# A change to a kernel

A Trainium2 kernel in raw Bass. Each change is traced through the code before it is run; then its result is given, and at the end why.

## The inputs

From the reference program:

~~~python
kernel_name = 'mk_sandwich_d2_jaxref_r8_92eb59'
~~~

The reference program's inputs, by name, type and shape:

~~~text
L0_attn_resid: float32 [4, 512, 128]
L0_attn_W_Q: float32 [32, 128, 32]
L0_attn_W_K: float32 [32, 128, 32]
L0_attn_W_V: float32 [256, 128, 1]
L0_attn_W_O: float32 [256, 1, 128]
L0_attn_b_Q: float32 [32, 32]
L0_attn_b_K: float32 [32, 32]
L0_attn_b_V: float32 [256, 1]
L0_attn_virtual_k: float32 [16, 32, 32]
L0_attn_virtual_v: float32 [16, 256, 1]
L0_ffn_wqkv: float32 [2, 128, 1536]
L0_ffn_q_scale: float32 [2, 64]
L0_ffn_k_scale: float32 [2, 64]
L0_ffn_wo: float32 [2, 512, 128]
L0_ffn_ln_g: float32 [2, 128]
L0_ffn_ln_b: float32 [2, 128]
L0_ffn_w1: float32 [2, 128, 682]
L0_ffn_b1: float32 [2, 682]
L0_ffn_w2: float32 [2, 341, 128]
L0_ffn_b2: float32 [2, 128]
L1_attn_gamma: float32 [128]
L1_attn_beta: float32 [128]
L1_attn_Wq: float32 [128, 128]
L1_attn_Wk: float32 [128, 128]
L1_attn_Wv: float32 [128, 128]
L1_attn_Wr: float32 [128, 128]
L1_attn_u_bias: float32 [16, 8]
L1_attn_v_bias: float32 [16, 8]
L1_attn_Wo: float32 [128, 128]
L1_attn_bo: float32 [128]
L1_attn_rel_pos_emb: float32 [1251, 128]
L1_ffn_w_gate: int32 [384, 128]
L1_ffn_w_up: int32 [384, 128]
L1_ffn_w_down: int32 [128, 384]
~~~

## The kernel

This version passes the check below. Parts that the changes do not touch are left out, as marked.

~~~python
from contextlib import ExitStack
import numpy as np
import concourse.bass as bass
from concourse import mybir
ALU = mybir.AluOpType
ACT = mybir.ActivationFunctionType
AX = mybir.AxisListType
F32 = mybir.dt.float32
F32R = mybir.dt.float32r
BF16 = mybir.dt.bfloat16
I32 = mybir.dt.int32
P = 128
B, N, D = 4, 512, 128
NT = N // P
# ... lines 15 to 18 left out
GH = P // AD
# ... lines 20 to 72 left out
            with nc.Block() as block:
                @block.sync
                def _(sp):
                    sp.dma_start(X[:], d["x"].rearrange("b (t p) d -> p (b t) d", p=P)).then_inc(x_in, 16)
                    sp.dma_start(wv[:], d["a_wv"]).then_inc(w_in, 16)
                    sp.dma_start(bv[:], d["a_bv"]).then_inc(w_in, 16)
                    sp.dma_start(mask[:], d["a_mask"]).then_inc(m_in, 16)
                    sp.dma_start(own[:], d["a_own"]).then_inc(m_in, 16)
                    for b in range(B):
                        sp.dma_start(V[P - AV:P, b, NT - 1, :], d["a_vv"]).then_inc(vv_in, 16)
                    sp.wait_ge(m_in, 32)
                    sp.wait_ge(vv_in, 16 * B)
                @block.gpsimd
                def _(pool):
                    nc.gpsimd.memset(x0[:], 0.0).then_inc(zeroed, 1)
                    pool.wait_ge(stats_done, 1)
                    nc.gpsimd.tensor_tensor(rstd[:], mv[:, :, 1], c["mhalf"][:, 0:TT], ALU.pow).then_inc(pow_done, 1)
                @block.vector
                def _(v):
                    v.wait_ge(x_in, 16)
                    for t in range(TT):
                        nc.vector.bn_stats(st[:, t, :], X[:, t, :]).then_inc(stats, 1)
                    v.wait_ge(stats, TT)
                    for t in range(TT):
                        nc.vector.bn_aggr(mv[:, t, :], st[:, t, :]).then_inc(stats, 1)
                    v.wait_ge(stats, 2 * TT)
                    nc.vector.tensor_scalar(mv[:, :, 1], mv[:, :, 1], EPS, None, ALU.add).then_inc(stats_done, 1)
                    v.wait_ge(pow_done, 1)
                    for t in range(TT):
                        if t >= 2:
                            v.wait_ge(xt_done, t - 1)
                        nc.vector.tensor_scalar(xn[:, t % 2, :], X[:, t, :], mv[:, t, 0:1], rstd[:, t:t + 1],
                                                ALU.subtract, ALU.mult).then_inc(xn_done, 1)
                    v.wait_ge(w_in, 32)
                    for n in range(TT + B):
                        v.wait_ge(v_ready, n + 1)
                        if n < TT:
                            r = P - AV if n % NT == NT - 1 else P
                            nc.vector.tensor_tensor(V[0:r, n // NT, n % NT, :], ps[0:r, 4 + n % 2, 0:AH * AR], bv[0:r],
                                                    ALU.add).then_inc(v_done, 1)
                        else:
                            for h in range(GH):
                                r = slice(32 * h, 32 * h + 32)
                                cols = slice(AR * h, AR * h + AR)
                                nc.vector.tensor_tensor(
                                    V0[r, n - TT], ps[r, 4 + n % 2, 0:AH * AR].rearrange("p (g c) -> p g c", g=AG)[:, :, cols],
                                    bv[r].rearrange("p (g c) -> p g c", g=AG)[:, :, cols], ALU.add).then_inc(v_done, 1)
                @block.tensor
                def _(pe):
                    for t in range(TT):
                        pe.wait_ge(xn_done, t + 1)
                        if t >= 4:
                            pe.wait_ge(xt_used, t - 3)
                        nc.tensor.transpose(ps[:, t % 4, 0:P], xn[:, t % 2, :], c["ident"][:]).then_inc(xt_done, 1)
                    pe.wait_ge(w_in, 32)
                    pe.wait_ge(xt_used, TT)
                    pe.wait_ge(x0_done, B)
                    for n in range(TT + B):
                        if n >= 2:
                            pe.wait_ge(v_done, n - 1 if n - 2 < TT else TT + GH * (n - 1 - TT))
                        if n < TT:
                            r = P - AV if n % NT == NT - 1 else P
                            nc.tensor.matmul(ps[0:r, 4 + n % 2, 0:AH * AR], xnT[:, P * n + AV:P * n + AV + r], wv[:],
                                             start=True, stop=True).then_inc(v_ready, 1)
                        else:
                            lhs = x0[:, n - TT].rearrange("p h k -> p (h k)")
                            nc.tensor.matmul(ps[:, 4 + n % 2, 0:AH * AR], lhs, wv[:],
                                             start=True, stop=True).then_inc(v_ready, 1)
                @block.scalar
                def _(act):
                    act.wait_ge(zeroed, 1)
                    for t in range(TT):
                        act.wait_ge(xt_done, t + 1)
                        if t % NT == 0:
                            first = ps[:, t % 4, 0:AV].rearrange("p (o k) -> p o k", o=1).to_broadcast([P, GH, AV])
                            nc.scalar.copy(x0[:, t // NT, :, 0:AV], first).then_inc(x0_done, 1)
                        nc.scalar.copy(xnT[:, P * t:P * t + P], ps[:, t % 4, 0:P]).then_inc(xt_used, 1)
            clear(nc, names)
        attention_groups(nc, s, zd, sd, ps, c, d, xnT, V, V0, own, W, bias, vk, mask)
def attention_groups(nc, s, zd, sd, ps, c, d, xnT, V, V0, own, W, bias, vk, mask):
# ... lines 153 to 159 stand in the diff
    Kst = [s.sb(f"Kst{i}", [P, GH, NB, KN], F32R) for i in range(2)]
    qh = s.sb("qh", [P, NB, N], F32R)
    ql = s.sb("ql", [P, NB, N], F32R)
    kh = s.sb("kh", [P, NB, KN], F32R)
    kl = s.sb("kl", [P, NB, KN], F32R)
    rot = s.sb("rot", [P, 4, N])
    Pm = s.sb("Pm", [P, 2, NT, PITCH])
    PT = s.sb("PT", [P, SLOTS, 10, P])
    P0 = s.sb("P0", [P, 2, NT, GH * 32])
    P0T = s.sb("P0T", [P, N])
    Vm = s.sb("Vm", [P, 2, NT, GH * SW])
    V0m = s.sb("V0m", [P, 2, GH * SW])
    zs = s.sb("zs", [P, 2, N])
    tab = s.sb("tab", [P, 2, N])
    nm = s.sb("nm", [P, 2, NT])
    names = (w0, w1, pj_ready, stt_done, added, hi_done, lo_done, s_ready, nm_ready, exp_done, t_done, evd, eva, pv_done,
             tab_in, pad_done, ones_done, p0_done, p0_tr, p0_ev, vm_done, z_ready, z_ev, z0, z1, bounced) = s.sems(
        *("w0 w1 pj_ready stt_done added hi_done lo_done s_ready nm_ready exp_done t_done evd eva pv_done "
          "tab_in pad_done ones_done p0_done p0_tr p0_ev vm_done z_ready z_ev z0 z1 bounced").split())
    w_in, z_out = (w0, w1), (z0, z1)
    bounce = [[nc.dram_tensor(f"bounce{k}{m}", (2, P, KN), F32, kind="Internal").ap() for m in range(4)] for k in range(2)]
    stk = [s.sems(f"stk{k}0", f"stk{k}1") for k in range(2)]
    STK = 16 * 2 * 4
    PJ, O, SA, SC, TB = 0, 1, 2, 4, 5
    S_of = {3: 0, 2: 528, 1: 1024, 0: 1296}
    S = ps[:, SA:SC + 1, :].rearrange("p a n -> p (a n)")
    width = lambda qt: P * (qt + 1) + AV
    TBANK = [[(qt, 0) for qt in range(NT)], [(qt, 1) for qt in range(1, NT)], [(2, 2), (3, 2), (3, 3)]]
    KEYS = ((0, 4), (4, 7), (7, 9), (9, 10))
    PARTS = ((0, (1, 0)), (1, (3, 2)))
    buf = lambda st: st // 2 % 2
    filled = lambda st: STK * (st // 2 + 1)
    loaded = lambda st: 48 * (st // 4 + 1)
    with nc.Block() as block:
        @block.sync
        def _(sp):
            def weights(g):
                if g >= 2:
                    sp.wait_ge(stt_done, 8 * (2 * g - 2))
                    sp.wait_ge(lo_done, 4 * (2 * g - 2))
                k = g % 2
                sp.dma_start(W[:, k], d["a_w"][g]).then_inc(w_in[k], 16)
                sp.dma_start(bias[:, k], d["a_b"][g]).then_inc(w_in[k], 16)
                sp.dma_start(vk[:, k], d["a_vk"][g]).then_inc(w_in[k], 16)
            def stack(st, m):
                i, k = m // 2, 4 * st + m
                width_ = (N, KN)[m % 2]
                dst, halves = ((Qst, (qh, ql)), (Kst, (kh, kl)))[m % 2]
                for j, (src, made) in enumerate(zip(halves, (hi_done, lo_done))):
                    sp.wait_ge(made, k + 1)
                    sp.dma_start(bounce[st % 2][m][j, :, 0:width_], src[:, i].bitcast(F32)).then_inc(bounced, 16)
                sp.wait_ge(bounced, 32 * (k + 1))
                if st >= 2:
                    sp.wait_ge(s_ready, 2 * (U * (st - 2) + GH * (i + 1)))
                for block, j in enumerate(((0, 1, 0, 1), (0, 0, 1, 1))[m % 2]):
                    sp.dma_start(dst[st % 2][32 * block:32 * block + 32, :, i].bitcast(F32),
                                 bounce[st % 2][m][j, :, 0:width_].rearrange("(h c) n -> c h n", h=GH)).then_inc(stk[st % 2][i], 16)
            def store(bb):
                g, b = bb // B, bb % B
                sp.wait_ge(z_ev, bb + 1)
                for h in range(GH):
                    r = GH * AR * g + AR * h
                    sp.dma_start(zd[b, r:r + AR, :], zs[SW * h:SW * h + AR, bb % 2, :]).then_inc(z_out[bb % 2], 16)
                    sp.dma_start(sd[b, GH * g + h:GH * g + h + 1, :], zs[SW * h + AR:SW * h + AR + 1, bb % 2, :])\
                        .then_inc(z_out[bb % 2], 16)
            weights(0)
            sp.dma_start(tab[:], d["a_tab"]).then_inc(tab_in, 16)
            weights(1)
            for m in range(4):
                stack(0, m)
            for st in range(STEPS):
                for m in range(4):
                    if st + 1 < STEPS:
                        stack(st + 1, m)
                    if m % 2 == 0 and 2 * st + m // 2 >= 2:
                        store(2 * st + m // 2 - 2)
                if st % 2 == 0 and 1 <= st // 2 and st // 2 + 1 < AG:
                    weights(st // 2 + 1)
            for bb in range(2 * STEPS - 2, 2 * STEPS):
                store(bb)
            for k in range(2):
                sp.wait_ge(z_out[k], 16 * 2 * GH * STEPS)
        @block.gpsimd
        def _(pool):
            def add_pair(st, m):
                k = 4 * st + m
                pool.wait_ge(stt_done, 2 * k + 2)
                half = rot[:, 2 * (m % 2), :]
                nc.gpsimd.tensor_tensor(half, half, rot[:, 2 * (m % 2) + 1, :], ALU.add).then_inc(added, 1)
            def split_lo(st, m):
                k = 4 * st + m
                pool.wait_ge(hi_done, k + 1)
                hi, lo = ((qh, ql), (kh, kl))[m % 2]
                if k >= 4:
                    pool.wait_ge(bounced, 32 * (k - 3))
                ins = nc.gpsimd.tensor_tensor(lo[:, m // 2, 0:N], rot[:, 2 * (m % 2), :], hi[:, m // 2, 0:N].bitcast(F32),
                                              ALU.subtract)
                if m % 2:
                    ins = nc.gpsimd.tensor_tensor(kl[:, m // 2, N:KN], vk[:, buf(st), :], kh[:, m // 2, N:KN].bitcast(F32),
                                                  ALU.subtract)
                ins.then_inc(lo_done, 1)
            def first_keys(u):
                bb, h = u // GH, u % GH
                pool.wait_ge(exp_done, 4 * u + 4)
                if h == 0 and bb >= 2:
                    pool.wait_ge(p0_tr, bb - 1)
                nc.gpsimd.tensor_copy(P0[:, bb % 2, :, 32 * h:32 * h + AV], Pm[:, u % 2, :, 0:AV]).then_inc(p0_done, 1)
            for j, pad in enumerate((P0, Vm, V0m)):
                nc.gpsimd.memset(pad[:], 0.0).then_inc(pad_done, 1)
                pool.wait_ge(pad_done, j + 1)
            for m in range(4):
                add_pair(0, m)
                split_lo(0, m)
            for k in range(UNITS):
                st = k // U + 1
                if k % 2 == 1 and st < STEPS:
                    add_pair(st, k % U // 2)
                first_keys(k)
                if k % 2 == 1 and st < STEPS:
                    split_lo(st, k % U // 2)
        @block.tensor
        def _(pe):
            def project(st, n):
                k = 8 * st + n
                b = NB * (st % 2) + n // 4
                if k >= 1:
                    pe.wait_ge(stt_done, k)
                if st % 2 == 0 and n == 0:
                    pe.wait_ge(w_in[buf(st)], loaded(st))
                nc.tensor.matmul(ps[:, PJ, :], W[:, buf(st), n % 4, :], xnT[:, b * N:(b + 1) * N], start=True, stop=True)\
                    .then_inc(pj_ready, 1)
            def scores(u, part):
                st = u // U
                q, k = Qst[st % 2], Kst[st % 2]
                i, h = u % U // GH, u % GH
                if h == 0 and part == 0:
                    pe.wait_ge(stk[st % 2][i], filled(st))
                if u >= 1:
                    pe.wait_ge(nm_ready, 4 * (u - 1) + 2 + 2 * part)
                todo = (((1, ((0, 272),)), (0, ((0, 144),))), ((3, ((0, 512), (512, 16))), (2, ((0, 400),))))[part]
                for qt, pieces in todo:
                    for at, w in pieces:
                        lo = S_of[qt] + at
                        ins = nc.tensor.matmul(S[:, lo:lo + w], q[:, h, i, P * qt:P * qt + P], k[:, h, i, at:at + w],
                                               start=True, stop=True)
                ins.then_inc(s_ready, 1)
            def transposes(u, k):
                if k == 1:
                    pe.wait_ge(exp_done, 4 * u + 4)
                    if u >= 1:
                        pe.wait_ge(evd, u)
                elif u >= 1:
                    pe.wait_ge(eva, 2 * u - (1 if k == 2 else 0))
                if k == 0 and u >= GH and u % GH == 0:
                    pe.wait_ge(p0_ev, u // GH)
                for j, (qt, kt) in enumerate(TBANK[k]):
                    at = AV + P * kt
                    ins = nc.tensor.transpose(ps[:, TB + k, P * j:P * j + P], Pm[:, u % 2, qt, at:at + P], c["ident"][:])
                ins.then_inc(t_done, 1)
            def first_transposes(bb):
                pe.wait_ge(p0_done, GH * (bb + 1))
                pe.wait_ge(eva, 2 * GH * (bb + 1))
# ... lines 322 to 340 stand in the diff
                nc.tensor.matmul(ps[:, O, :], V0m[:, bb % 2, :], P0T[:], start=False, stop=True, skip_group_check=True)\
                    .then_inc(z_ready, 1)
            for n in range(8):
                project(0, n)
            pe.wait_ge(ones_done, 4)
            for k in range(UNITS + 4):
                if k < UNITS:
                    scores(k, 0)
                if k >= GH and k % GH == 1:
                    first_transposes(k // GH - 1)
                if k < UNITS:
                    if k // U + 1 < STEPS:
                        project(k // U + 1, k % U)
                    scores(k, 1)
# ... lines 355 to 365 stand in the diff
                k = 8 * st + n
                v.wait_ge(pj_ready, k + 1)
                if k >= 4:
                    v.wait_ge(lo_done, (k - 4) // 2 + 1)
                nc.vector.scalar_tensor_tensor(rot[:, n % 4, :], ps[:, PJ, :], bias[:, buf(st), n % 4:n % 4 + 1], tab[:, n % 2, :],
                                               ALU.add, ALU.mult).then_inc(stt_done, 1)
            def maxima(u, part):
                if part == 0 and u >= 2:
                    v.wait_ge(t_done, 3 * (u - 1))
                    v.wait_ge(p0_done, u - 1)
                v.wait_ge(s_ready, 2 * u + part + 1)
                for qt in PARTS[part][1]:
                    w = width(qt)
                    nc.vector.tensor_tensor_reduce(
                        out=Pm[:, u % 2, qt, 0:w], in0=S[:, S_of[qt]:S_of[qt] + w], in1=mask[:, N + AV - w:N + AV],
                        scale=-SCALE, scalar=-BIG, op0=ALU.add, op1=ALU.min, accum_out=nm[:, u % 2, qt:qt + 1]).then_inc(nm_ready, 1)
# ... lines 382 to 388 stand in the diff
                v.wait_ge(p0_tr, bb + 1)
                if bb >= 1:
                    v.wait_ge(z_ready, bb)
                nc.vector.tensor_copy(P0T[:], ps[:, TB, :]).then_inc(p0_ev, 1)
            def group_values(bb):
                g, b = bb // B, bb % B
                if bb >= 2:
                    v.wait_ge(z_ready, bb - 1)
                nc.vector.tensor_copy(
                    Vm[:, bb % 2].rearrange("p t (h x) -> p t h x", h=GH)[:, :, :, 0:AR],
                    V[:, b, :, g * GH * AR:(g + 1) * GH * AR].rearrange("p t (h r) -> p t h r", h=GH)).then_inc(vm_done, 1)
                nc.vector.tensor_tensor(V0m[:, bb % 2, :].rearrange("p (h x) -> p h x", h=GH)[:, :, 0:AR],
                                        V0[:, b, g, :].rearrange("p (o r) -> p o r", o=1).to_broadcast([P, GH, AR]),
                                        own[:].rearrange("p (h o) -> p h o", o=1).to_broadcast([P, GH, AR]),
                                        ALU.mult).then_inc(vm_done, 1)
            def outputs(bb):
                v.wait_ge(z_ready, bb + 1)
                if bb >= 2:
                    v.wait_ge(z_out[bb % 2], 16 * 2 * GH * (bb // 2))
                nc.vector.tensor_copy(zs[:, bb % 2, :], ps[:, O, :]).then_inc(z_ev, 1)
            v.wait_ge(tab_in, 16)
            v.wait_ge(w_in[0], 48)
            for n in range(8):
                rotate_half(0, n)
            v.wait_ge(pad_done, 3)
            for k in range(2):
                nc.vector.memset(Vm[:, k].rearrange("p t (h x) -> p t h x", h=GH)[:, :, :, AR:AR + 1], 1.0).then_inc(ones_done, 1)
                nc.vector.tensor_copy(V0m[:, k].rearrange("p (h x) -> p h x", h=GH)[:, :, AR], own[:]).then_inc(ones_done, 1)
            for k in range(UNITS + 5):
                if k < UNITS:
                    maxima(k, 0)
                if k >= GH and k % GH == 1:
                    first_evacuate(k // GH - 1)
                if k < UNITS:
                    if k // U + 1 < STEPS:
                        rotate_half(k // U + 1, k % U)
                    maxima(k, 1)
                    if k % GH == 2:
                        group_values(k // GH)
                if 1 <= k <= UNITS:
                    evacuate(k - 1)
                if k >= 8 and k % GH == 0:
                    outputs(k // GH - 2)
        @block.scalar
        def _(act):
            def split_hi(st, m):
                k = 4 * st + m
                act.wait_ge(added, k + 1)
                if k >= 4:
                    act.wait_ge(bounced, 32 * (k - 3))
                hi = (qh, kh)[m % 2]
                if m % 2:
                    if st % 2 == 0:
                        act.wait_ge(w_in[buf(st)], loaded(st))
                    nc.scalar.copy(kh[:, m // 2, N:KN], vk[:, buf(st), :])
                nc.scalar.copy(hi[:, m // 2, 0:N], rot[:, 2 * (m % 2), :]).then_inc(hi_done, 1)
            def exps(u):
                for part, tiles in PARTS:
                    act.wait_ge(nm_ready, 4 * u + 2 * part + 2)
                    for qt in tiles:
                        row = Pm[:, u % 2, qt, 0:width(qt)]
                        nc.scalar.activation(row, row, ACT.Exp, scale=-1.0, bias=nm[:, u % 2, qt:qt + 1]).then_inc(exp_done, 1)
            def evacuate(u):
# ... lines 452 to 458 stand in the diff
                split_hi(0, m)
            for k in range(UNITS + 1):
                if k < UNITS:
                    exps(k)
                if k >= 1:
                    evacuate(k - 1)
                if k % 2 == 1 and k < UNITS and k // U + 1 < STEPS:
                    split_hi(k // U + 1, k % U // 2)
    clear(nc, [*names, *stk[0], *stk[1]])
def rope_tables():
    freq = (np.float32(10000.0) ** (np.arange(AD // 2, dtype=np.float32) / np.float32(AD / 2))).astype(np.float32)
    freq = np.concatenate([freq, freq])
    ang = (np.arange(N, dtype=np.float32)[:, None] / freq[None, :]).astype(np.float32)
    sign = np.where(np.arange(AD) < AD // 2, -1.0, 1.0)
    cos, sin = np.cos(ang).T, np.sin(ang).T * sign[:, None]
    t = np.stack([cos, sin], axis=1)
    return np.tile(t, (GH, 1, 1)).astype(np.float32)
def by_group(w):
    w = w.reshape(AG, GH, w.shape[1], w.shape[2]).transpose(0, 2, 1, 3)
    return w.reshape(AG, w.shape[1], -1)
def swap(w):
    return np.roll(w, w.shape[-1] // 2, axis=-1)
def arrays_of(i):
    a = {"x": i["L0_attn_resid"]}
    wq, wk, bq, bk = i["L0_attn_W_Q"], i["L0_attn_W_K"], i["L0_attn_b_Q"], i["L0_attn_b_K"]
    a["a_w"] = np.stack([by_group(w) for w in (wq, swap(wq), wk, swap(wk))], axis=2)
    a["a_b"] = np.stack([by_group(b[:, None, :])[:, 0] for b in (bq, swap(bq), bk, swap(bk))], axis=2)
    a["a_vk"] = by_group(i["L0_attn_virtual_k"].transpose(1, 0, 2)).reshape(AG, AV, P).transpose(0, 2, 1)
    a["a_vv"] = i["L0_attn_virtual_v"].reshape(AV, AH * AR)
    a["a_wv"] = i["L0_attn_W_V"].reshape(AH * AR, D).T
    a["a_bv"] = np.broadcast_to(i["L0_attn_b_V"].reshape(1, AH * AR), (P, AH * AR))
    a["a_wo"] = i["L0_attn_W_O"].reshape(2, P, D).transpose(1, 0, 2)
    a["a_sel"] = np.repeat(np.eye(AH, dtype=np.float32), AR, axis=1).reshape(AH, 2, P)
    a["a_tab"] = rope_tables()
    a["a_own"] = np.repeat(np.eye(GH, dtype=np.float32), AD, axis=0)
    a["ident"] = np.eye(P, dtype=np.float32)
    kk = np.arange(P)
    a["a_mask"] = np.concatenate([np.zeros((P, N + AV - P)), np.where(kk[None, :] > kk[:, None], BIG, 0.0)], axis=1).astype(np.float32)
    return a
def output_and_residual(nc, X, zd, sd, ps, c, d):
    with ExitStack() as ctx:
        s = Store(nc, ctx, "o")
        wo = s.sb("wo", [P, 2, D])
        sel = s.sb("sel", [AH, 2, P])
        z = s.sb("z", [P, B, 2, N])
        sums = s.sb("sums", [AH, B, N])
        nrm = Norm(s, "on")
        names = w_in, z_in, s_in, r_done, r_ready, z_done, y_done, link_, pow_, var_ = s.sems(
            *"w_in z_in s_in r_done r_ready z_done y_done link pow var".split())
        with nc.Block() as block:
            @block.sync
            def _(sp):
                sp.dma_start(sums[:], sd.rearrange("b h n -> h b n")).then_inc(s_in, 16)
                sp.dma_start(sel[:], d["a_sel"]).then_inc(w_in, 16)
                for b in range(B):
                    sp.dma_start(z[:, b], zd[b].rearrange("(j p) n -> p j n", p=P)).then_inc(z_in, 16)
                sp.dma_start(wo[:], d["a_wo"]).then_inc(w_in, 16)
                sp.wait_ge(w_in, 32)
            @block.tensor
            def _(pe):
                def spread(b):
                    pe.wait_ge(r_done, b + 1)
                    for j in range(2):
                        if b >= 1:
                            pe.wait_ge(z_done, 2 * b - 1 + j)
                        nc.tensor.matmul(ps[:, 1 + j, :], sel[:, j, :], sums[:, b, :], start=True, stop=True)\
                            .then_inc(r_ready, 1)
                pe.wait_ge(w_in, 32)
                spread(0)
                for b in range(B):
                    if b + 1 < B:
                        spread(b + 1)
                    pe.wait_ge(z_done, 2 * b + 2)
                    if b >= 2:
                        pe.wait_ge(var_, 2 * (b - 2) + 2)
                    for t in range(NT):
                        for j in range(2):
                            ins = nc.tensor.matmul(ps[:, 3 + b % 2, P * t:P * t + P], z[:, b, j, P * t:P * t + P], wo[:, j, :],
                                                   start=(j == 0), stop=(j == 1))
                    ins.then_inc(y_done, 1)
# ... lines 539 to 593 left out
def local_layers(nc, X, ps, c, d):
    with ExitStack() as ctx:
# ... lines 596 to 650 left out
        PT = s.sb("PT", [P, 2, 4, P])
# ... lines 652 to 661 left out
        names = (xb_ready, pe_zero, sh_copy, sh_dma, tr, hT_done, hn_done, qkv_ready, qk_ev, v_ev, sq_done, sq_used, cs_done, added, ss_done, rr_done,
                 rot_done, qkT_ready, qT_ev, kT_ev, s_ready, sm_done, exp_done, pt_ready, pt_ev, pv_done, on_done,
                 oT_ready, oT_ev, y_ready, y_used, up_ready, ug_done, gelu_done, ua_done, h_done, hT2_ready, hT2_ev,
                 y2_ready, y2_used, link_, var_, pow_) = s.sems(
            *("xb_ready pe_zero sh_copy sh_dma tr hT_done hn_done qkv_ready qk_ev v_ev sq_done sq_used cs_done added ss_done rr_done rot_done "
              "qkT_ready qT_ev kT_ev s_ready sm_done exp_done pt_ready pt_ev pv_done on_done oT_ready oT_ev y_ready "
# ... lines 668 to 674 left out
        with nc.Fori(0, B) as b:
            with nc.Block() as block:
# ... lines 677 to 716 left out
                def _(act):
                    for l in range(FL):
                        act.wait_ge(tr, 2 * l + 1)
                        nc.scalar.copy(hT[:], ps[:, 0, :]).then_inc(hT_done, 1)
                        for t in range(NT + 2):
                            if t < NT:
# ... lines 723 to 732 left out
                                if l and t == 0:
                                    act.wait_ge(pv_done, UL * l)
# ... lines 735 to 784 left out
                def _(pe):
# ... lines 786 to 789 left out
                    for l in range(FL):
# ... lines 791 to 836 left out
                        def values(k):
                            u = UL * l + k
                            t, hp = k // HP, k % HP
                            T = NT * l + t
                            pe.wait_ge(pt_ev, u + 1)
                            if hp == 0 and T >= 2:
                                pe.wait_ge(on_done, T - 1)
                            for j in range(2):
                                h = 2 * hp + j
                                kts = [0, 1] if t else [1]
                                for i in kts:
                                    ins = nc.tensor.matmul(ps[:, 5 + T % 2, FD * h:FD * h + FD], PT[:, u % 2, 2 * j + i, :],
                                                           Vb[:, t - 1 + i, FD * h:FD * h + FD], start=(i == kts[0]), stop=(i == 1))
                            ins.then_inc(pv_done, 1)
# ... lines 851 to 865 left out
                        for k in range(UL + 2):
# ... lines 867 to 870 left out
                            if k >= 2:
                                values(k - 2)
# ... lines 873 to 907 left out
                def _(v):
# ... lines 909 to 916 left out
                    for l in range(FL):
# ... lines 918 to 962 left out
                        def p_evac(k):
                            u = UL * l + k
                            v.wait_ge(pt_ready, u + 1)
                            if u >= 2:
                                v.wait_ge(pv_done, u - 1)
                            nc.vector.tensor_copy(PT[:, u % 2].rearrange("p j n -> p (j n)"), ps[:, 3 + u % 2, :]).then_inc(pt_ev, 1)
                        def divide(t):
# ... lines 970 to 972 left out
                            v.wait_ge(pv_done, UL * l + HP * (t + 1))
# ... lines 974 to 1081 left out
RG = 4
# ... lines 1083 to 1223 left out
def relative_heads(nc, s, X, ps, c, d, Qu, Qv, Kst, Rst, V, wo, bo, hm, sel):
# ... lines 1225 to 1233 left out
    PT = s.sb("PT", [P, 2, NT, N])
    Vm = s.sb("Vm", [P, NT, RG, P])
# ... lines 1236 to 1242 left out
    names = (qv_done, qu_done, bd_ready, bd_ev, wr0, wr1, wr2, rd0, rd1, rd2, rd3, rd4, ac_ready, sx_done, exp_done, t_ready,
             t_ev, pv_done, rs_done, on_done, zeroed, vm_done, rs_tr, rs_ev, rs_ready, o_ev, y_ready, y_done, link_, var_, pow_) = s.sems(
        *("qv_done qu_done bd_ready bd_ev wr0 wr1 wr2 rd0 rd1 rd2 rd3 rd4 ac_ready sx_done exp_done t_ready t_ev pv_done rs_done "
# ... lines 1246 to 1251 left out
    with nc.Fori(0, B) as b:
        with nc.Block() as block:
# ... lines 1254 to 1273 left out
            def _(pool):
                nc.gpsimd.memset(Vm[:], 0.0).then_inc(zeroed, 1)
# ... lines 1276 to 1278 left out
            def _(pe):
# ... lines 1280 to 1304 left out
                def values(n):
                    h, kt = n // NT, n % NT
                    if kt == 0:
                        pe.wait_ge(t_ev, NT * (h + 1))
                    if n == 0:
                        pe.wait_ge(vm_done, RG)
                    r = 32 * (h // RG)
                    nc.tensor.matmul(ps[r:r + 32, 6, :], Vm[:, kt, h // RG, 32 * (h % RG):32 * (h % RG) + 32],
                                     PT[:, h % 2, kt, :], start=(h % RG == 0 and kt == 0),
                                     stop=(h % RG == RG - 1 and kt == NT - 1)).then_inc(pv_done, 1)
                for k in range(STEPS + LAG + 6):
                    if k < STEPS:
                        relative(k)
                    for part, late in ((content, LAG), (turn, LAG + 2), (values, LAG + 6)):
# ... lines 1319 to 1331 left out
            def _(act):
# ... lines 1333 to 1347 left out
                for k in range(STEPS + LAG):
                    if k < STEPS:
                        relative(k)
                    if 1 <= k <= RG:
                        r = k - 1
                        nc.scalar.copy(Vm[:, :, :, 40 * r:40 * r + RD],
# ... lines 1354 to 1359 left out
                act.wait_ge(pv_done, STEPS)
                nc.scalar.copy(oT[:], ps[:, 6, :]).then_inc(o_ev, 1)
            @block.vector
            def _(v):
# ... lines 1364 to 1378 left out
                def evacuate(n):
                    v.wait_ge(t_ready, n + 1)
                    h, lt = n // NT, n % NT
                    if h >= 2:
                        v.wait_ge(pv_done, NT * (h - 1))
                    nc.vector.tensor_copy(PT[:, h % 2, :, P * lt:P * lt + P],
# ... lines 1385 to 1578 left out
        ps = ctx.enter_context(nc.psum_tensor("ps", [P, 8, 512], F32))
# ... lines 1580 to 1613 left out
~~~

## The check

Each version is built for the chip and then run in the instruction-level simulator with its race detector on. The run must end, and the outputs must be finite and agree with the reference within bounds. A version can fail by a data race, a semaphore race, a deadlock, NaN or inf, wrong values, a read of memory that it has not written, or a refusal by the build. The simulator fills memory that was never written with NaN and refuses most reads of bytes that still belong to an earlier tile. The race detector takes semaphore waits and drains, with what follows from them, as order. Queue order serves between TensorE's matmuls and transposes, except in the row-tile case below; on another engine it does not order a compute instruction's write after an earlier compute instruction's read, whatever the distance. It also counts as data races, when nothing orders them, two engines on one PSUM bank and 32-partition quadrant, reads included; two matmuls from different row tiles of one tiling mode into one bank and quadrant; and two Pool instructions in which different Q7 cores both read or both write the same 16 partitions, the cores being counted from each operand's start partition. A wait on an engine's compute instruction covers its earlier compute instructions. Most reads of SBUF or PSUM bytes last written under another tensor's name are refused, padding included.

## Change 1, to the kernel above

~~~diff
--- before.py
+++ after.py
@@ -153,7 +153,7 @@
     STEPS = AG * B // NB
     U = NB * GH
     UNITS = STEPS * U
-    SLOTS = 2 * GH
+    SLOTS = 3
     SW = 32
     SCALE = AD ** -0.5
     Qst = [s.sb(f"Qst{i}", [P, GH, NB, N], F32R) for i in range(2)]
@@ -322,19 +322,19 @@
                 for qt in range(NT):
                     ins = nc.tensor.transpose(ps[:, TB, P * qt:P * qt + P], P0[:, bb % 2, qt, :], c["ident"][:])
                 ins.then_inc(p0_tr, 1)
-            def values(bb, kts):
-                if kts[0] == 0:
+            def values(u):
+                bb, h = u // GH, u % GH
+                if h == 0:
                     pe.wait_ge(vm_done, 2 * bb + 2)
-                    pe.wait_ge(eva, 2 * GH * (bb + 1))
-                    pe.wait_ge(evd, GH * (bb + 1))
                     if bb >= 1:
                         pe.wait_ge(z_ev, bb)
-                for kt in kts:
+                pe.wait_ge(eva, 2 * u + 2)
+                pe.wait_ge(evd, u + 1)
+                for kt in range(NT):
                     a, z = KEYS[kt]
-                    for h in range(GH):
-                        ins = nc.tensor.matmul(ps[SW * h:SW * h + SW, O, P * kt:N], Vm[:, bb % 2, kt, SW * h:SW * h + SW],
-                                               PT[:, (GH * bb + h) % SLOTS, a:z, :].rearrange("p j n -> p (j n)"),
-                                               start=kt == 0, stop=False, skip_group_check=True)
+                    ins = nc.tensor.matmul(ps[SW * h:SW * h + SW, O, P * kt:N], Vm[:, bb % 2, kt, SW * h:SW * h + SW],
+                                           PT[:, u % SLOTS, a:z, :].rearrange("p j n -> p (j n)"),
+                                           start=kt == 0, stop=False, skip_group_check=True)
                 ins.then_inc(pv_done, 1)
             def first_values(bb):
                 pe.wait_ge(p0_ev, bb + 1)
@@ -355,11 +355,10 @@
                 if 1 <= k <= UNITS:
                     for part in (1, 2, 0):
                         transposes(k - 1, part)
-                bb = (k - 5) // GH
-                if k >= 5 and (k - 5) % GH < 3 and bb < UNITS // GH:
-                    values(bb, ((0,), (1,), (2, 3))[(k - 5) % GH])
-                    if (k - 5) % GH == 2:
-                        first_values(bb)
+                if 2 <= k < UNITS + 2:
+                    values(k - 2)
+                    if k % GH == 1:
+                        first_values((k - 2) // GH)
         @block.vector
         def _(v):
             def rotate_half(st, n):
@@ -382,7 +381,7 @@
             def evacuate(u):
                 v.wait_ge(t_done, 3 * u + 1)
                 if u >= SLOTS:
-                    v.wait_ge(pv_done, 3 * (u // GH - 2) + 2)
+                    v.wait_ge(pv_done, u - SLOTS + 1)
                 nc.vector.tensor_copy(PT[:, u % SLOTS, 4:7, :].rearrange("p j n -> p (j n)"), ps[:, TB + 1, 0:3 * P])\
                     .then_inc(evd, 1)
             def first_evacuate(bb):
@@ -452,7 +451,7 @@
                 for order, (k, a, z) in enumerate(((2, 7, 10), (0, 0, 4))):
                     act.wait_ge(t_done, 3 * u + 2 + order)
                     if u >= SLOTS:
-                        act.wait_ge(pv_done, 3 * (u // GH - 2) + 3)
+                        act.wait_ge(pv_done, u - SLOTS + 1)
                     nc.scalar.copy(PT[:, u % SLOTS, a:z, :].rearrange("p j n -> p (j n)"), ps[:, TB + k, 0:P * (z - a)])\
                         .then_inc(eva, 1)
             for m in range(4):
~~~

### Trace

1. The diff, hunk by hunk.
 - Hunk 1: `SLOTS = 2 * GH` becomes 3, so `PT` shrinks to [P, 3, 10, P].
 - Hunk 2: `values` runs per unit u instead of per batch-group bb and key range. It touches bank O = 1, `Vm`, `PT`, and waits on `vm_done`, `z_ev`, `eva`, `evd`. It increments `pv_done` once per unit.
 - Hunk 3: the PE loop calls `values(k - 2)` for 2 <= k < UNITS + 2, and `first_values` at k % GH == 1.
 - Hunks 4 and 5: the vector and scalar `evacuate` wait for `pv_done` >= u - SLOTS + 1.

2. Constants. The stack pattern `"(h c) n -> c h n"` fills 32 rows from 128 with h=GH, so GH = 4. `NB * (st % 2) + n // 4` with eight projections per step fits NB = 2, so U = 8. `a_wo` reshaped to (2, P, D) gives 256 value rows. UNITS = STEPS * U = AG * B * GH, at least 16, so bb = 1 and units 4 to 7 exist.

3. Hunk 1, space: `PT` goes from 8 to 3 slots of 10 * 128 * 4 = 5120 bytes, which frees 25600 bytes per partition. No space question remains.

4. Hunk 2, does the accumulation survive the reordering? Head h writes partitions 32h to 32h+31 of bank O. Its kt=0 matmul has `start=kt == 0` and covers columns 0:512. The Trainium skill's PSUM page says that such a clear reaches the bank on the quadrants written, here one quadrant only. So unit 1's start at partitions 32:64 leaves unit 0's sums in quadrant 0. Later kt cover 128:512, 256:512 and 384:512, and `KEYS` gives 3, 2 and 1 blocks, so widths 384, 256 and 128 match. `first_values` then adds over 128 partitions with `start=False`, all bits being set. The contraction is 128 rows throughout, so these are column tiles, not different row tiles. The numbers hold.

5. Hunks 4 and 5, slot reuse. Does `evacuate(3)` overwrite slot 0 too early? Slot 0 was read by `values(0)`, whose last matmul makes `pv_done` 1, and the wait is 3 - 3 + 1 = 1. For u=10 the wait is 8, which is `values(7)`, the previous holder of slot 1. The wait on the last matmul covers the earlier ones. Both evacuating engines carry the wait. In the other direction, `values(u)` waits for `eva` 2u + 2 and `evd` u + 1, all three pieces of the slot. No race on `PT`.

6. Can the engines pass the new `pv_done` waits? Vector and scalar run `evacuate(3)` in their iteration k=4. PE issues `values(0)` in iteration k=2, after `transposes(0, …)` in k=1. Its needs are `evd` 1 and `eva` 2, from iteration 1 of vector and scalar, and `vm_done` 2 from `group_values(0)`, which the vector loop runs at k=2 before `evacuate(1)`. That vector trip needs `s_ready` up to 6, from scores(2, 0) and scores(2, 1), issued earlier in PE's k=2. So this goes through.

7. Trip k=5 on PE. `first_transposes(0)` needs `p0_done` 4 and `eva` 8, which scalar gives in k=4. `values(3)` needs `evd` 4 from vector k=4. Then 5 % 4 == 1 and `first_values(0)` waits for `p0_ev` 1, which vector supplies by `first_evacuate(0)` in its k=5, after maxima(5, 0) whose scores are already issued. So `z_ready` becomes 1 in this trip.

8. Trip k=6 on PE. scores(6, 0), project, scores(6, 1) and the three transposes of unit 5 are issued. Then `values(4)` runs with bb = 1, h = 0. It waits for `vm_done` 4: `group_values(1)` stands in vector k=6, reachable since scores(6, …) are issued. Next comes
 `if bb >= 1:` / `pe.wait_ge(z_ev, bb)`, that is `z_ev` >= 1.

9. Who raises `z_ev` to 1, and when? Only `outputs(0)` on the vector engine, by `nc.vector.tensor_copy(zs[:, bb % 2, :], ps[:, O, :]).then_inc(z_ev, 1)`. Its call is unchanged: `if k >= 8 and k % GH == 0:` / `outputs(k // GH - 2)`. With GH = 4 the first call is at vector k=8, at the end of that trip. `z_ready` 1 has long been there; the place in the program is what matters.

10. Can vector reach k=8 while PE stands at k=6? Vector finishes k=6: `evacuate(5)` needs `t_done` 16, from transposes(5, 1), issued before `values(4)`, and `pv_done` 3, from `values(2)`. At k=7 `maxima(7, 0)` waits `v.wait_ge(s_ready, 2 * u + part + 1)`, that is 15. scores(6, 1) brought `s_ready` to 14. scores(7, 0) stands in PE's trip k=7, behind the blocked wait. So vector waits for PE, and PE waits for vector's trip 8. No other engine increments `s_ready` or `z_ev`.

11. Did the earlier placement avoid this? The removed lines ran `values(1, (0,))` at k=5 + 4 = 9, after scores(8) and scores(9), so `outputs(0)` at vector k=8 could run. The new placement is three trips earlier while `outputs` stayed where it was. For general bb the wait at PE k=4bb + 2 needs vector k=4bb + 4, so every bb >= 1 has the cycle.

12. Remaining places. The last PE trip would be k = UNITS + 1, inside `range(UNITS + 4)`, with `first_values` there. `V0m` and `Vm` reuse still hangs on `z_ready`. `P0T` is rewritten only after `z_ready` bb. Nothing in trips 0 to 6 showed an unordered access or an uninitialised read; `Vm` padding and ones are covered by `pad_done` and `ones_done` waits.

13. Weighing. The cycle of steps 8 to 10 depends on program order alone, so it occurs on every schedule, at the second batch. No race or wrong value precedes it. The forecast is a deadlock: PE held at `z_ev` >= 1, vector held at `s_ready` >= 15.

Verdict before the run: it deadlocks (chance of passing: 3 in 100).

### Result

The version deadlocked.

~~~text
DeadlockException: Deadlock detected!
simulate(): machine quiescent with 15 timeline(s) still parked — deadlock:
  Core 0: DVE waits for PE, PE waits for DVE.
  The program has branches, so an instruction said to be still to come may never run.
  Core 0: DVE is stuck at I-6207 (CustomDveAnt, kernel.py:378): a_s_ready (Sem124) is 14 and must be >= 15. PE I-2189 (Matmult, kernel.py:303) wo
~~~

## Trying a fix

Steps 8 to 11 found this fault: DVE's `a_s_ready` 14 against 15 is `maxima(7, 0)`. The cut text names PE I-2189, whose own wait is not shown. `outputs(bb - 1)` must run by vector trip 4bb + 2; moving it keeps the early `values`.

~~~diff
--- before.py
+++ after.py
@@ -427,6 +427,6 @@
                 if 1 <= k <= UNITS:
                     evacuate(k - 1)
-                if k >= 8 and k % GH == 0:
-                    outputs(k // GH - 2)
+                if k >= 6 and k % GH == 2:
+                    outputs(k // GH - 1)
         @block.scalar
         def _(act):
~~~

Vector trip 6 now ends with `outputs(0)`; its `z_ready` 1 comes from PE trip 5, and `evacuate(5)` needs only `transposes(5, 1)` and `values(2)`, both issued before `values(4)` waits. The last call falls at k = UNITS + 2, inside the range. The new risk is the earlier `z_out` wait: `store(bb - 2)` follows stacks fed by vector trips before 4bb + 6, so no new cycle appears. Bank O stays guarded by `z_ready` and `z_ev`. Chance of passing: 90 in 100.

The patched version passed the check.

The pass confirms that the cycle is gone, with no race or wrong value behind it; the patched version was not run on a chip. The patch cures the fault and keeps the per-unit `values` and the three slots. It gives up vector's two extra trips before it waits on `z_ready` and `z_out`. By the code, the end of vector trip 4bb + 1 would serve too: `z_ready` bb comes from PE trip 4bb + 1.

## Why change 1 failed

The rule is that a wait can be met only if the steps ahead of the raising instruction, in its own engine's program order, need nothing that stands behind the wait. The change moved the first PE instructions of a batch group earlier and left the evacuation of bank O in place. Before it, at bb = 1, the old placement of `values` put the scores of three further units, 7 to 9, ahead of the `z_ev` wait. Vector needs those of units 7 and 8 to reach the end of its trip 8, where `outputs(0)` stands, and that protected these lines. The cycle comes from the semaphore waits in each engine's program order, so a chip would hang as well (not run).

The trace in hindsight. The forecast of a deadlock was right. Steps 8 to 10 decided it, and step 11's general claim holds too: PE trip 4bb + 2 against vector trip 4bb + 4. GH = 4 and NB = 2 in step 2, and with them U = 8, were inferred, as the lines that set `AD` and `NB` are left out; the count of 14 against 15 agrees with GH = 4. The failing run stopped too early to test the slot waits of step 5 over a full run; the patched version keeps `SLOTS` and those waits, and it passed.

To carry over. When a change moves a consumer earlier in one engine's unrolled loop, recompute for each wait it carries the trip in which the other engine raises that semaphore, and what that engine must itself wait for up to the raising instruction, inside that trip as well.
